# A change to a kernel

A Trainium2 kernel in raw Bass. Each change is traced through the code before it is run; then its result is given, and at the end why.

## The inputs

From the reference program:

~~~python
kernel_name = 'mk_adaln_ffn_d1_seqx_r8_ca1eb2'
~~~

The reference program's inputs, by name, type and shape:

~~~text
x: float32 [64, 32, 512]
cond_128: float32 [64, 128]
L0_cond_W0: float32 [128, 128]
L0_cond_b0: float32 [128]
L0_cond_W1: float32 [128, 128]
L0_cond_b1: float32 [128]
L0_cond_W2: float32 [128, 8]
L0_cond_b2: float32 [8]
L0_cond_weight: float32 [8, 32, 32, 1]
L0_cond_bias_k: float32 [8, 32]
L0_ffn_w_gate: float32 [256, 512]
L0_ffn_s_wgate: float32 [256]
L0_ffn_w_up: float32 [256, 512]
L0_ffn_s_wup: float32 [256]
L0_ffn_w_down: float32 [512, 256]
L0_ffn_s_wdown: float32 [512]
L0_ffn_inv_gate: float32 [512]
L0_ffn_inv_up: float32 [512]
L0_ffn_inv_inter: float32 [256]
~~~

## The kernel

This version passes the check below. Lines that stand in the diff are not repeated here, as marked.

~~~python
from contextlib import ExitStack
import concourse.bass as bass
from concourse import mybir
ALU = mybir.AluOpType
ACT = mybir.ActivationFunctionType
AX_X = mybir.AxisListType.X
F32 = mybir.dt.float32
BF16 = mybir.dt.bfloat16
FP16 = mybir.dt.float16
U16 = mybir.dt.uint16
I32 = mybir.dt.int32
FP16_ONE = 0x3C00
BF16_ONE = 0x3F80
P = 128
QMAX = 127.0
SCALE_FLOOR = 1e-08
SWIGLU_LIMIT = 10.0
HALF_OFFSET = 1536.0
ROUND_MAGIC = 1.5 * 2.0**23 + float(0x6600)
LAG = dict(mix=0, y=0, xs=1, amax=2, scale=2, quant=2, turn=3, qT=3, gate_up=3, gate=4, silu=4, siluw=4, up=4,
           inter=4, xi=4, amax_i=5, scale_i=5, quant_i=5, turn_i=6, qiT=6, down=6, res=6)
DEPTH = max(LAG.values())
SCALE_I_SLOT = LAG["scale_i"] - LAG["scale"]
def cond_columns(HID, B, K):
    at, where = 0, {}
    for name, n in (("emb", B), ("w0", HID), ("w1", HID), ("w2", K), ("b0", 1), ("b1", 1)):
        where[name] = (at, at + n)
        at += n
    return where, at
def top_half(ap):
    return ap.bitcast(BF16).rearrange("p (n two) -> p n two", two=2)[:, :, 1]
def low_fp16(ap):
    return ap.bitcast(FP16).rearrange("p (n two) -> p n two", two=2)[:, :, 0]
def adaln_ffn_kernel(nc: bass.Bass, x, cond_pack, b2, mix_stack, ident, w_gate_up, w_down, rows, out):
    ROWS, H = x.shape
    B, K = b2.shape
    C = ROWS // B
    G = P // C
    T = ROWS // P
    I = w_down.shape[0]
    HC, IC = H // P, I // P
    HID = P
    cols, cond_width = cond_columns(HID, B, K)
    WARM_COLUMNS = 256
# ... lines 45 to 54 stand in the diff
    out_tiles = out.rearrange("(t p) h -> t p h", p=P)
    with ExitStack() as ctx:
        def sb(name, shape, dt=F32):
            return ctx.enter_context(nc.sbuf_tensor(name, shape, dt))
        def sem(name):
            return ctx.enter_context(nc.semaphore(name))
        cond = sb("cond", [P, cond_width])
        b2_sb = sb("b2_sb", [B, K])
        mix = sb("mix", [STACK, MIX_WIDTH])
        eyes = sb("eyes", [P, 2 * P], U16)
        eye16 = eyes[:, 0:P].bitcast(FP16)
        eye_bf = eyes[0:B, P:P + B].bitcast(BF16)
        wgu = sb("wgu", [P, PARTS, HC, 2 * I])
        wd = sb("wd", [P, PARTS, IC, H])
        row_sb = sb("row_sb", [P, rows.shape[0]])
        swd = row_sb[:, 0:H]
        inv_gu = row_sb[:, H:3 * H].rearrange("p (n h) -> p n h", n=2)
        swg, swu, inv_i = (row_sb[:, 3 * H + n * I:3 * H + (n + 1) * I] for n in range(3))
        ones = sb("ones", [P, 1])
        h1 = sb("h1", [HID, B])
# ... lines 75 to 91 stand in the diff
        xs = sb("xs", [P, XS_BUFS, 2, H])
        qT = sb("qT", [P, 2, 2 * HC, P], BF16)
        glu = sb("glu", [P, 2, I])
        inter = sb("inter", [P, 2, I], BF16)
        xi = sb("xi", [P, XI_BUFS, I])
        qiT = sb("qiT", [P, 2, IC, P], BF16)
        res = sb("res", [P, RES_BUFS, H])
        amax = sb("amax", [P, SLOTS, 3])
        scales = sb("scales", [P, SLOTS, 3, 4])
        rscales = sb("rscales", [P, SLOTS, 3, 4])
        def gu_scale(of, c, half):
            return of[:, c, 0, half:half + 1]
        def inter_scale(of, c):
            return of[:, c + SCALE_I_SLOT, 1, 0:1]
        bank = ctx.enter_context(nc.psum_tensor("bank", [P, 8, 512], F32))
        mix_ps = [bank[:, 0, :], bank[:, 1, :]]
        tr_ps = [bank[:, 2 + b, :].bitcast(FP16) for b in range(2)]
        gu_ps = [bank[:, 4, :], bank[:, 5, :]]
# ... lines 110 to 123 stand in the diff
        eye_in = sem("eye_in")
        wgu_in = [sem("wgu_first_in"), sem("wgu_second_in")]
        wd_in = sem("wd_in")
        swd_in = sem("swd_in")
        inv_in = sem("inv_in")
        glu_rows_in = sem("glu_rows_in")
        x_in = [sem(f"x_in_{t}") for t in range(T)]
        h_mm = sem("h_mm")
        h_act = sem("h_act")
# ... lines 133 to 161 stand in the diff
        qg_done = sem("qg_done")
        qu_done = sem("qu_done")
        tr_done = sem("tr_done")
        qT_done = sem("qT_done")
        gu_done = sem("gu_done")
        gate_done = sem("gate_done")
        silu_done = sem("silu_done")
        siluw_done = sem("siluw_done")
        up_done = sem("up_done")
        inter_done = sem("inter_done")
        xi_done = sem("xi_done")
        amax_i_done = sem("amax_i_done")
        qi_done = sem("qi_done")
        tri_done = sem("tri_done")
        qiT_done = sem("qiT_done")
        down_done = sem("down_done")
        res_done = sem("res_done")
        last_down_done = sem("last_down_done")
        last_res_done = sem("last_res_done")
        last_stored = sem("last_stored")
        def wait_tile(eng, s, c):
            if c >= 0:
                eng.wait_ge(s, c + 1)
        def has(s, stage):
            return 0 <= s - LAG[stage] < T
        def rscales_ready(eng, slot):
            eng.wait_ge(rscale_done, slot + 1)
        def wgu_rows(n):
            return slice(n * HC // WGU_LOADS, (n + 1) * HC // WGU_LOADS)
        def spare(c):
            return c >= T - 4 and c % 2 == 1
        LAST_HALVES = (slice(0, H // 2), slice(H // 2, H))
        def down_bank(c):
# ... lines 195 to 227 stand in the diff
                wait_tile(sp, res_done, c)
                sp.dma_start(out_tiles[c], res[:, c % RES_BUFS, :]).then_inc(out_stored[c % RES_BUFS], 16)
            for n, half in enumerate(LAST_HALVES):
                sp.wait_ge(last_res_done, n + 1)
                sp.dma_start(out_tiles[T - 1][:, half], res[:, (T - 1) % RES_BUFS, half]).then_inc(last_stored, 16)
            for b in range(RES_BUFS):
                sp.wait_ge(out_stored[b], 16 * len(range(b, T - 1, RES_BUFS)))
            sp.wait_ge(last_stored, 16 * len(LAST_HALVES))
# ... lines 236 to 244 stand in the diff
                flag = pool.value_load(split_flag[0:1, 0:1], min_val=0, max_val=2**31 - 1)
                with pool.If(flag != 0):
                    for part in range(1, PARTS):
                        if part > 1:
                            pool.wait_ge(wgu_split, part - 1)
                        whole, rest = (wgu[:, n].rearrange("p c n -> p (c n)") for n in (part - 1, part))
                        nc.gpsimd.tensor_tensor(rest, whole, top_half(whole), ALU.subtract).then_inc(wgu_split, 1)
                pool.end_ifs()
            for s in range(T + DEPTH):
                if has(s, "siluw"):
                    c = s - LAG["siluw"]
                    if c == 0:
                        pool.wait_ge(glu_rows_in, 16)
                    wait_tile(pool, silu_done, c)
                    nc.gpsimd.tensor_tensor(glu[:, c % 2, :], glu[:, c % 2, :], swu, ALU.mult).then_inc(siluw_done, 1)
                if has(s, "xs"):
                    c = s - LAG["xs"]
                    halves = 1 if c == 0 else 2
                    wait_tile(pool, y_done, c)
                    wait_tile(pool, tr_done, c - XS_BUFS)
                    nc.gpsimd.tensor_tensor(xs[:, c % XS_BUFS, 0:halves],
                                            y[:, c % Y_BUFS, :].unsqueeze(1).broadcast_to((P, halves, H)),
                                            inv_gu[:, 0:halves], ALU.mult).then_inc(xs_done, 1)
                    if c == 2:
                        split_wgu()
                if has(s, "xi"):
                    c = s - LAG["xi"]
                    wait_tile(pool, inter_done, c)
                    wait_tile(pool, tri_done, c - XI_BUFS)
# ... lines 274 to 280 stand in the diff
                act.wait_ge(h_mm, n + 1)
# ... lines 282 to 317 stand in the diff
                    nc.scalar.activation(glu[:, c % 2, :], glu[:, c % 2, :], ACT.Silu).then_inc(silu_done, 1)
                if has(s, "qiT"):
                    c = s - LAG["qiT"]
                    wait_tile(act, tri_done, c)
# ... lines 322 to 328 stand in the diff
                    nc.scalar.activation(qT[:, c % 2].rearrange("p c n -> p (c n)"), tr_ps[c % 2], ACT.Copy,
                                         bias=-HALF_OFFSET).then_inc(qT_done, 1)
                if has(s, "y"):
                    evict_y(s - LAG["y"])
                if has(s, "quant"):
# ... lines 334 to 341 stand in the diff
                    nc.scalar.activation(xi[:, c % XI_BUFS, :], xi[:, c % XI_BUFS, :], ACT.Copy, bias=ROUND_MAGIC,
# ... lines 343 to 390 stand in the diff
                        dve.wait_ge(glu_rows_in, 16)
                    wait_tile(dve, gu_done, c)
                    nc.vector.scalar_tensor_tensor(out=glu[:, c % 2, :], in0=gu_ps[c % 2][:, 0:I], scalar=gu_scale(scales, c, 0),
                                                   in1=swg, op0=ALU.mult, op1=ALU.mult).then_inc(gate_done, 1)
                if has(s, "amax"):
                    c = s - LAG["amax"]
                    wait_tile(dve, xs_done, c)
                    nc.vector.tensor_reduce(amax[:, c, 0:2], xs[:, c % XS_BUFS], AX_X, ALU.max,
                                            apply_absolute_value=True).then_inc(amax_done, 1)
                if has(s, "amax_i"):
                    c = s - LAG["amax_i"]
# ... lines 402 to 421 stand in the diff
                    nc.vector.scalar_tensor_tensor(out=up_ps[c % 2], in0=gu_ps[c % 2][:, I:2 * I], scalar=gu_scale(scales, c, 1),
                                                   in1=glu[:, c % 2, :], op0=ALU.mult, op1=ALU.mult).then_inc(up_done, 1)
                if has(s, "inter"):
                    c = s - LAG["inter"]
                    wait_tile(dve, up_done, c)
                    wait_tile(dve, xi_done, c - 2)
                    nc.vector.tensor_scalar(inter[:, c % 2, :], up_ps[c % 2], SWIGLU_LIMIT, -SWIGLU_LIMIT,
                                            ALU.min, ALU.max).then_inc(inter_done, 1)
                if has(s, "res") and s - LAG["res"] < T - 1:
                    c = s - LAG["res"]
                    wait_tile(dve, down_done, c)
                    if c >= RES_BUFS:
                        dve.wait_ge(out_stored[c % RES_BUFS], 16 * (c // RES_BUFS))
# ... lines 435 to 446 stand in the diff
                dve.wait_ge(last_down_done, n + 1)
                nc.vector.scalar_tensor_tensor(out=res[:, b, half], in0=mix_ps[n][:, half], scalar=inter_scale(scales, T - 1),
                                               in1=x_sb[:, T - 1, half], op0=ALU.mult, op1=ALU.add).then_inc(last_res_done, 1)
        @block.tensor
        def _(pe):
            def part(name):
                return cond[:, cols[name][0]:cols[name][1]]
            def keep_warm(times):
                for _ in range(times):
                    nc.tensor.matmul(warm_ps, cond[:, 0:P], cond[:, 0:WARM_COLUMNS], start=True, stop=True)
            pe.wait_ge(cond_in, 16)
            nc.tensor.matmul(h_ps[0], part("w0"), part("emb"), start=True, stop=True).then_inc(h_mm, 1)
            pe.wait_ge(h_act, 1)
# ... lines 460 to 481 stand in the diff
                        pe.wait_ge(blocks_dve, n + 1)
                        pe.wait_ge(blocks_act, n + 1)
                pe.wait_ge(x_in[c], 16)
# ... lines 485 to 504 stand in the diff
                        wait_tile(pe, qiT_done, c - 1)
                        rounded = low_fp16(xi[:, c % XI_BUFS, :])
# ... lines 507 to 519 stand in the diff
                                last = nc.tensor.matmul(down_bank(c), qiT[:, c % 2, i, :], top_half(wd[:, n, i]),
                                                        start=(n == 0 and i == 0), stop=(n == PARTS - 1 and i == IC - 1))
                        last.then_inc(down_done, 1)
                    if has(s, "gate_up"):
                        c = s - LAG["gate_up"]
                        b = c % 2
                        if c == 0:
                            for n in range(WGU_LOADS):
                                pe.wait_ge(wgu_in[n], 16)
# ... lines 529 to 534 stand in the diff
                                for h in range(HC):
                                    last = nc.tensor.matmul(gu_ps[b][:, half * I:(half + 1) * I], qT[:, b, half * HC + h, :],
                                                            top_half(wgu[:, n, h])[:, half * I:(half + 1) * I],
                                                            start=(n == 0 and h == 0), stop=(n == parts - 1 and h == HC - 1))
                        last.then_inc(gu_done, 1)
                wait_tile(pe, qiT_done, T - 1)
                wait_tile(pe, res_done, T - 3)
                for m, cut in enumerate(LAST_HALVES):
                    for n in range(PARTS):
                        for i in range(IC):
                            last = nc.tensor.matmul(mix_ps[m][:, cut], qiT[:, (T - 1) % 2, i, :], top_half(wd[:, n, i])[:, cut],
# ... lines 546 to 559 stand in the diff
                steps(1)
            with pe.Else():
                steps(PARTS)
            pe.end_ifs()
def build(nc, arrays, out_shape):
    args = [nc.dram_tensor(name, a.shape, mybir.dt.from_np(a.dtype), kind="ExternalInput").ap()
            for name, a in arrays.items()]
    args.append(nc.dram_tensor("out", out_shape, F32, kind="ExternalOutput").ap())
    adaln_ffn_kernel(nc, *args)
def kernel(x, cond_128, L0_cond_W0, L0_cond_b0, L0_cond_W1, L0_cond_b1, L0_cond_W2, L0_cond_b2, L0_cond_weight,
           L0_cond_bias_k, L0_ffn_w_gate, L0_ffn_s_wgate, L0_ffn_w_up, L0_ffn_s_wup, L0_ffn_w_down, L0_ffn_s_wdown,
           L0_ffn_inv_gate, L0_ffn_inv_up, L0_ffn_inv_inter):
    import numpy as np
    import concourse.bacc as bacc
    from concourse.bass_utils import run_bass_kernel_spmd
    B, C, H = x.shape
    K = L0_cond_W2.shape[1]
    mix = np.concatenate([np.asarray(L0_cond_weight).reshape(K, C * C), np.asarray(L0_cond_bias_k)], axis=1)
    identities = np.zeros((P, 2 * P), np.uint16)
    identities[np.arange(P), np.arange(P)] = FP16_ONE
    identities[np.arange(P), P + np.arange(P)] = BF16_ONE
    arrays = {
        "x": np.asarray(x).reshape(B * C, H),
        "cond_pack": np.concatenate([np.asarray(cond_128).T, L0_cond_W0, L0_cond_W1, L0_cond_W2,
                                     np.asarray(L0_cond_b0)[:, None], np.asarray(L0_cond_b1)[:, None]], axis=1),
        "b2": np.tile(np.asarray(L0_cond_b2)[None, :], (B, 1)),
        "mix_stack": np.tile(mix, (96 // K, 1)),
        "ident": identities,
        "w_gate_up": np.concatenate([np.asarray(L0_ffn_w_gate).T, np.asarray(L0_ffn_w_up).T], axis=1),
        "w_down": np.asarray(L0_ffn_w_down).T,
        "rows": np.concatenate([L0_ffn_s_wdown, L0_ffn_inv_gate, L0_ffn_inv_up, L0_ffn_s_wgate, L0_ffn_s_wup,
                                L0_ffn_inv_inter]),
    }
    arrays = {name: np.ascontiguousarray(a) for name, a in arrays.items()}
    nc = bacc.Bacc("TRN2", target_bir_lowering=False, num_devices=1)
    build(nc, arrays, (B * C, H))
    r = run_bass_kernel_spmd(nc, [arrays], core_ids=[0])
    return r.results[0]["out"].reshape(B, C, H)
~~~

## The check

Each version is built for the chip and then run in the instruction-level simulator with its race detector on. The run must end, and the outputs must be finite and agree with the reference within bounds. A version can fail by a data race, a semaphore race, a deadlock, NaN or inf, wrong values, a read of memory that it has not written, or a refusal by the build. The simulator fills memory that was never written with NaN and refuses most reads of bytes that still belong to an earlier tile. The race detector takes semaphore waits and drains, with what follows from them, as order. Queue order serves between TensorE's matmuls and transposes, except in the row-tile case below; on another engine it does not order a compute instruction's write after an earlier compute instruction's read, whatever the distance. It also counts as data races, when nothing orders them, two engines on one PSUM bank and 32-partition quadrant, reads included; two matmuls from different row tiles of one tiling mode into one bank and quadrant; and two Pool instructions in which different Q7 cores both read or both write the same 16 partitions, the cores being counted from each operand's start partition. A wait on an engine's compute instruction covers its earlier compute instructions. Most reads of SBUF or PSUM bytes last written under another tensor's name are refused, padding included.

## Change 1, to the kernel above

~~~diff
--- before.py
+++ after.py
@@ -45,10 +45,12 @@
     WGU_LOADS = 2
     BLOCK_SHARES = ((0, 2), (2, T))
     OG = P // C
+    EARLY = BLOCK_SHARES[0][1] * G
     PARTS = 3
     QUAD = 32
     STACK = PARTS * QUAD
     MIX_WIDTH = C * C + C
+    MIX_CUT = MIX_WIDTH // 2
     SLOTS = T + SCALE_I_SLOT
     XS_BUFS, Y_BUFS, RES_BUFS, XI_BUFS = 3, 3, 3, 3
     x_tiles = x.rearrange("(t p) h -> t p h", p=P)
@@ -75,17 +77,15 @@
         h2 = sb("h2", [HID, B])
         logits = sb("logits", [B, K])
         neg_max = sb("neg_max", [B, 1])
-        exps = sb("exps", [B, K])
-        exp_sum = sb("exp_sum", [B, 1])
-        exp_rsum = sb("exp_rsum", [B, 1])
-        att = sb("att", [B, PARTS, K])
-        att_stack = sb("att_stack", [B, PARTS, QUAD // K, K], BF16)
+        exps = sb("exps", [B, QUAD // K, K])
+        sum_rows = sb("sum_rows", [STACK, C], BF16)
         attT = sb("attT", [STACK, B], BF16)
         blocks_all = sb("blocks_all", [P, T, G, C])
         bias_col = sb("bias_col", [P, T])
+        norm_col = sb("norm_col", [P, T])
         low_sum = sb("low_sum", [P, WGU_LOADS])
         split_flag = sb("split_flag", [1, 1], I32)
-        low_out = sb("low_out", [P, WGU_LOADS, HC * 2 * I // WGU_LOADS], BF16)
+        low_out = sb("low_out", [P, HC * 2 * I // WGU_LOADS], BF16)
         warm = sb("warm", [1, 3])
         x_sb = sb("x_sb", [P, T, H])
         y = sb("y", [P, Y_BUFS, H], BF16)
@@ -110,14 +110,17 @@
         up_ps = [bank[:, 4 + b, 0:I] for b in range(2)]
         tri_ps = bank[:, 6, :].bitcast(FP16)
         down_ps = bank[:, 7, :]
-        agg_ps = bank[:, 4, :].rearrange("p (n b) -> p n b", b=B)
+        first_agg_ps = bank[:, 2, 64:64 + C // OG * EARLY].rearrange("p (n b) -> p n b", b=EARLY)
+        SLIDES = C + OG - 1
+        slid_agg_ps = bank[:, 3:8, :].rearrange("p m (n b) -> p (m n) b", b=B)
         h_ps = [bank[:, 0, 0:B], bank[:, 1, 0:B]]
         logit_ps = bank[0:B, 2, 0:K]
-        attT_ps = bank[0:STACK, 3, 0:B // 2].bitcast(BF16)
-        bias_ps = bank[:, 0, 0:T]
-        flag_ps = bank[0:1, 7, 0:1]
+        attT_ps = bank[0:STACK, 1, WARM_COLUMNS:WARM_COLUMNS + B // 2].bitcast(BF16)
+        bias_ps = bank[:, 1, 512 - 2 * T:512 - T]
+        sum_ps = bank[:, 1, 512 - T:]
+        flag_ps = bank[0:1, 3, 0:1]
         spare_down_ps = bank[:, 0, :]
-        warm_ps = bank[:, 6, 0:WARM_COLUMNS]
+        warm_ps = bank[:, 1, 0:WARM_COLUMNS]
         cond_in = sem("cond_in")
         b2_in = sem("b2_in")
         mix_in = sem("mix_in")
@@ -133,29 +136,37 @@
         logit_mm = sem("logit_mm")
         softmax_step = sem("softmax_step")
         exp_done = sem("exp_done")
-        mix_low_step = sem("mix_low_step")
-        stack_step = sem("stack_step")
+        mix_dve_step = sem("mix_dve_step")
+        mix_pool_step = sem("mix_pool_step")
+        part_done = sem("part_done")
         attT_mm = sem("attT_mm")
         attT_done = sem("attT_done")
         agg_mm = sem("agg_mm")
+        slid_agg_mm = sem("slid_agg_mm")
         blocks_dve = sem("blocks_dve")
         blocks_act = sem("blocks_act")
         bias_mm = sem("bias_mm")
         bias_done = sem("bias_done")
         ones_done = sem("ones_done")
-        stack_zeroed = sem("stack_zeroed")
+        exps_zeroed = sem("exps_zeroed")
+        sum_rows_set = sem("sum_rows_set")
+        norm_done = sem("norm_done")
         blocks_zeroed = sem("blocks_zeroed")
         amax_set = sem("amax_set")
-        low_done = sem("low_done")
+        low_first_done = sem("low_first_done")
+        low_second_done = sem("low_second_done")
         flag_mm = sem("flag_mm")
         flag_done = sem("flag_done")
         wgu_split = sem("wgu_split")
-        wd_step = sem("wd_step")
+        wd_pool_step = sem("wd_pool_step")
+        wd_dve_step = sem("wd_dve_step")
         out_stored = [sem(f"out_stored_{b}") for b in range(RES_BUFS)]
         mix_done = sem("mix_done")
         y_done = sem("y_done")
         xs_done = sem("xs_done")
         xs_up_done = sem("xs_up_done")
+        qT_up_done = sem("qT_up_done")
+        amax_up_done = sem("amax_up_done")
         amax_done = sem("amax_done")
         scale_done = sem("scale_done")
         rscale_done = sem("rscale_done")
@@ -195,33 +206,50 @@
             return spare_down_ps if spare(c) else down_ps
         def wd_flat(part):
             return wd[:, part].rearrange("p c n -> p (c n)")
-        def place_blocks(copy, share, pairs):
-            first, end = BLOCK_SHARES[share]
-            for m, s in pairs:
-                src = agg_ps[m * C:(m + 1) * C].rearrange("p n (t s) -> p t n s", s=G)[:, first:end, :, s]
-                dst = blocks_all[s * C:(s + 1) * C, first:end, s, :].rearrange("p t (n m) -> p t n m", m=OG)[:, :, :, m]
-                last = copy(dst, src)
+        def place_first_blocks(copy, quarters):
+            first, end = BLOCK_SHARES[0]
+            for m in quarters:
+                for s in range(G):
+                    src = first_agg_ps[m * C:(m + 1) * C].rearrange("p n (t s) -> p t n s", s=G)[:, :, :, s]
+                    dst = blocks_all[s * C:(s + 1) * C, first:end, s, :].rearrange("p t (n m) -> p t n m", m=OG)[:, :, :, m]
+                    last = copy(dst, src)
             return last
-        dve_pairs = [(m, s) for m in range(2) for s in range(G)]
-        act_pairs = [(m, s) for m in range(2, OG) for s in range(G)]
+        def place_other_blocks(copy, samples):
+            first, end = BLOCK_SHARES[1]
+            for s in samples:
+                src = slid_agg_ps[s * C:(s + 1) * C, OG - 1 - s:OG - 1 - s + C]
+                last = copy(blocks_all[s * C:(s + 1) * C, first:end, s, :],
+                            src.rearrange("p o (t s) -> p t o s", s=G)[:, first:end, :, s])
+            return last
+        def slid_quarters(n):
+            whole = [m for m in range(OG) if 0 <= n + m - (OG - 1) < C]
+            return [whole[0:1], whole[1:]] if whole[0] == 1 else [whole]
+        dve_quarters, act_quarters = range(0, 2), range(2, OG)
+        dve_samples, act_samples = range(0, G // 2), range(G // 2, G)
+        def low_halves(n):
+            flat = wgu[:, 0, wgu_rows(n)].rearrange("p c n -> p (c n)").bitcast(U16)
+            return flat.rearrange("p (n two) -> p n two", two=2)[:, :, 0]
         block = ctx.enter_context(nc.Block())
         @block.sync
         def _(sp):
             def load_x(t):
                 sp.dma_start(x_sb[:, t, :], x_tiles[t]).then_inc(x_in[t], 16)
-            sp.dma_start(cond[:], cond_pack).then_inc(cond_in, 16)
-            load_x(0)
-            sp.dma_start(b2_sb[:], b2).then_inc(b2_in, 16)
-            sp.dma_start(eyes[:], ident).then_inc(eye_in, 16)
-            sp.dma_start(row_sb[:, H:3 * H], rows[H:3 * H].partition_broadcast(P)).then_inc(inv_in, 16)
-            load_x(1)
-            for n in range(WGU_LOADS):
+            def load_wgu(n):
                 sp.dma_start(wgu[:, 0, wgu_rows(n)],
                              w_gate_up.rearrange("(c p) n -> p c n", p=P)[:, wgu_rows(n)]).then_inc(wgu_in[n], 16)
+            sp.dma_start(cond[:], cond_pack).then_inc(cond_in, 16)
+            sp.dma_start(mix[:], mix_stack).then_inc(mix_in, 16)
+            sp.dma_start(b2_sb[:], b2).then_inc(b2_in, 16)
+            load_x(0)
+            sp.dma_start(eyes[:], ident).then_inc(eye_in, 16)
+            sp.dma_start(wd[:, 0], w_down.rearrange("(c p) n -> p c n", p=P)).then_inc(wd_in, 16)
+            sp.dma_start(row_sb[:, 0:H], rows[0:H].partition_broadcast(P)).then_inc(swd_in, 16)
+            load_x(1)
+            load_wgu(0)
+            sp.dma_start(row_sb[:, H:3 * H], rows[H:3 * H].partition_broadcast(P)).then_inc(inv_in, 16)
+            load_wgu(1)
             load_x(2)
             sp.dma_start(row_sb[:, 3 * H:], rows[3 * H:].partition_broadcast(P)).then_inc(glu_rows_in, 16)
-            sp.dma_start(wd[:, 0], w_down.rearrange("(c p) n -> p c n", p=P)).then_inc(wd_in, 16)
-            sp.dma_start(row_sb[:, 0:H], rows[0:H].partition_broadcast(P)).then_inc(swd_in, 16)
             for t in range(3, T):
                 load_x(t)
             for c in range(T - 1):
@@ -236,9 +264,21 @@
         @block.gpsimd
         def _(pool):
             nc.gpsimd.memset(ones[:], 1.0).then_inc(ones_done, 1)
-            nc.gpsimd.memset(att_stack[:], 0.0).then_inc(stack_zeroed, 1)
+            nc.gpsimd.memset(exps[:], 0.0).then_inc(exps_zeroed, 1)
             nc.gpsimd.memset(amax[:], 1.0).then_inc(amax_set, 1)
             nc.gpsimd.memset(blocks_all[:], 0.0).then_inc(blocks_zeroed, 1)
+            pool.wait_ge(mix_in, 16)
+            for n in range(2):
+                rest = mix[0:(2 - n) * QUAD, MIX_CUT:]
+                if n:
+                    pool.wait_ge(mix_pool_step, 1)
+                nc.gpsimd.tensor_tensor(rest, rest, top_half(rest), ALU.subtract).then_inc(mix_pool_step, 1)
+            pool.wait_ge(mix_pool_step, 2)
+            pool.wait_ge(wd_in, 16)
+            pool.wait_ge(swd_in, 16)
+            nc.gpsimd.tensor_tensor(wd[:, 0], wd[:, 0], swd.unsqueeze(1).broadcast_to((P, IC, H)), ALU.mult).then_inc(wd_pool_step, 1)
+            pool.wait_ge(wd_pool_step, 1)
+            nc.gpsimd.tensor_tensor(wd_flat(1), wd_flat(0), top_half(wd_flat(0)), ALU.subtract).then_inc(wd_pool_step, 1)
             pool.wait_ge(inv_in, 16)
             def split_wgu():
                 pool.wait_ge(flag_done, 1)
@@ -274,7 +314,6 @@
                     nc.gpsimd.tensor_tensor(xi[:, c % XI_BUFS, :], inter[:, c % 2, :], inv_i, ALU.mult).then_inc(xi_done, 1)
         @block.scalar
         def _(act):
-            act.dma_start(mix[:], mix_stack).then_inc(mix_in, 16)
             act.wait_ge(ones_done, 1)
             nc.scalar.activation(warm[:, 0:1], ones[0:1, :], ACT.Gelu)
             for n, (h, bias) in enumerate(((h1, "b0"), (h2, "b1"))):
@@ -282,36 +321,39 @@
                 nc.scalar.activation(h[:], h_ps[n], ACT.Gelu, bias=cond[:, cols[bias][0]:cols[bias][1]]).then_inc(h_act, 1)
             nc.scalar.activation(warm[:, 1:2], ones[0:1, :], ACT.Exp)
             act.wait_ge(softmax_step, 2)
-            nc.scalar.activation(exps[:], logits[:], ACT.Exp, bias=neg_max[:], accum_out=exp_sum[:]).then_inc(exp_done, 1)
+            act.wait_ge(exps_zeroed, 1)
+            nc.scalar.activation(exps[:, 0, :], logits[:], ACT.Exp, bias=neg_max[:]).then_inc(exp_done, 1)
             nc.scalar.activation(warm[:, 2:3], ones[0:1, :], ACT.Silu)
             act.wait_ge(agg_mm, 1)
             act.wait_ge(blocks_zeroed, 1)
-            place_blocks(nc.scalar.copy, 0, act_pairs).then_inc(blocks_act, 1)
-            place_blocks(nc.scalar.copy, 1, act_pairs[0:3])
+            place_first_blocks(nc.scalar.copy, act_quarters).then_inc(blocks_act, 1)
+            act.wait_ge(slid_agg_mm, 1)
+            place_other_blocks(nc.scalar.copy, act_samples).then_inc(blocks_act, 1)
+            act.wait_ge(norm_done, 1)
             act.wait_ge(bias_done, 1)
             def evict_y(c):
                 wait_tile(act, mix_done, c)
                 wait_tile(act, xs_done, c - Y_BUFS)
                 if c == Y_BUFS:
                     act.wait_ge(xs_up_done, 1)
-                nc.scalar.activation(y[:, c % Y_BUFS, :], mix_ps[c % 2], ACT.Identity,
+                nc.scalar.activation(y[:, c % Y_BUFS, :], mix_ps[c % 2], ACT.Identity, scale=norm_col[:, c:c + 1],
                                      bias=bias_col[:, c:c + 1]).then_inc(y_done, 1)
-            def sum_low_halves(n):
-                act.wait_ge(wgu_in[n], 16)
-                halves = wgu[:, 0, wgu_rows(n)].rearrange("p c n -> p (c n)").bitcast(U16).rearrange("p (n two) -> p n two", two=2)
-                nc.scalar.activation(low_out[:, n], halves[:, :, 0], ACT.Copy, accum_out=low_sum[:, n:n + 1]).then_inc(low_done, 1)
             def quantise(c, half, done):
                 nc.scalar.activation(xs[:, c % XS_BUFS, half, :], xs[:, c % XS_BUFS, half, :], ACT.Copy, bias=ROUND_MAGIC,
                                      scale=gu_scale(rscales, c, half)).then_inc(done, 1)
             evict_y(0)
-            place_blocks(nc.scalar.copy, 1, act_pairs[3:5])
             evict_y(1)
-            place_blocks(nc.scalar.copy, 1, act_pairs[5:]).then_inc(blocks_act, 1)
-            for n in range(WGU_LOADS):
-                sum_low_halves(n)
+            act.wait_ge(wgu_in[1], 16)
+            nc.scalar.activation(low_out[:], low_halves(1), ACT.Copy, accum_out=low_sum[:, 1:2]).then_inc(low_second_done, 1)
+            rscales_ready(act, 0)
+            quantise(0, 0, qg_done)
             act.wait_ge(flag_mm, 1)
             nc.scalar.copy(split_flag[:].bitcast(F32), flag_ps).then_inc(flag_done, 1)
-            for s in range(2, T + DEPTH):
+            wait_tile(act, tr_done, 0)
+            nc.scalar.activation(qT[:, 0, 0:HC].rearrange("p c n -> p (c n)"), tr_ps[0][:, 0:H], ACT.Copy,
+                                 bias=-HALF_OFFSET).then_inc(qT_done, 1)
+            evict_y(2)
+            for s in range(3, T + DEPTH):
                 if has(s, "silu"):
                     c = s - LAG["silu"]
                     wait_tile(act, gate_done, c)
@@ -322,7 +364,7 @@
                     wait_tile(act, down_done, c - 2)
                     nc.scalar.activation(qiT[:, c % 2].rearrange("p c n -> p (c n)"), tri_ps[:, 0:I], ACT.Copy,
                                          bias=-HALF_OFFSET).then_inc(qiT_done, 1)
-                if has(s, "qT"):
+                if has(s, "qT") and s > LAG["qT"]:
                     c = s - LAG["qT"]
                     wait_tile(act, tr_done, c)
                     wait_tile(act, gu_done, c - 2)
@@ -334,8 +376,7 @@
                     c = s - LAG["quant"]
                     rscales_ready(act, c)
                     quantise(c, 0, qg_done)
-                    if c > 0:
-                        quantise(c, 1, qu_done)
+                    quantise(c, 1, qu_done)
                 if has(s, "quant_i"):
                     c = s - LAG["quant_i"]
                     rscales_ready(act, c + SCALE_I_SLOT)
@@ -343,48 +384,66 @@
                                          scale=inter_scale(rscales, c)).then_inc(qi_done, 1)
         @block.vector
         def _(dve):
-            rest = mix[0:2 * QUAD, :]
-            low = mix[0:QUAD, :]
-            early = 2 * MIX_WIDTH // 3
+            def scale_slot(slot):
+                if slot < T:
+                    wait_tile(dve, amax_done, slot)
+                if 0 <= slot - SCALE_I_SLOT < T:
+                    wait_tile(dve, amax_i_done, slot - SCALE_I_SLOT)
+                nc.vector.tensor_scalar(scales[:, slot, :, 0:2], amax[:, slot, :].unsqueeze(1).broadcast_to((P, 2, 3)),
+                                        1.0 / QMAX, SCALE_FLOOR, ALU.mult, ALU.max).then_inc(scale_done, 1)
+                dve.wait_ge(scale_done, slot + 1)
+                nc.vector.reciprocal(rscales[:, slot, :, 0:2], scales[:, slot, :, 0:2]).then_inc(rscale_done, 1)
+            for n in range(PARTS):
+                nc.vector.memset(sum_rows[n * QUAD:(n + 1) * QUAD], 0.0 if n else 1.0).then_inc(sum_rows_set, 1)
+            rest = mix[0:2 * QUAD, 0:MIX_CUT]
+            low = mix[0:QUAD, 0:MIX_CUT]
             dve.wait_ge(mix_in, 16)
-            nc.vector.tensor_tensor(rest, rest, top_half(rest), ALU.subtract).then_inc(mix_low_step, 1)
+            nc.vector.tensor_tensor(rest, rest, top_half(rest), ALU.subtract).then_inc(mix_dve_step, 1)
             dve.wait_ge(logit_mm, 1)
             dve.wait_ge(b2_in, 16)
             nc.vector.tensor_tensor(logits[:], logit_ps, b2_sb[:], ALU.add).then_inc(softmax_step, 1)
             dve.wait_ge(softmax_step, 1)
             nc.vector.tensor_reduce(neg_max[:], logits[:], AX_X, ALU.max, negate=True).then_inc(softmax_step, 1)
-            dve.wait_ge(mix_low_step, 1)
-            nc.vector.tensor_tensor(low[:, :early], low[:, :early], top_half(low[:, :early]), ALU.subtract).then_inc(mix_low_step, 1)
+            dve.wait_ge(mix_dve_step, 1)
+            nc.vector.tensor_tensor(low, low, top_half(low), ALU.subtract).then_inc(mix_dve_step, 1)
             dve.wait_ge(exp_done, 1)
-            nc.vector.reciprocal(exp_rsum[:], exp_sum[:]).then_inc(softmax_step, 1)
-            dve.wait_ge(softmax_step, 3)
-            nc.vector.tensor_scalar(att[:, 0, :], exps[:], exp_rsum[:], None, ALU.mult).then_inc(softmax_step, 1)
-            dve.wait_ge(softmax_step, 4)
-            dve.wait_ge(stack_zeroed, 1)
-            for part in range(PARTS):
-                if part:
-                    dve.wait_ge(stack_step, 2 * part)
-                if part < PARTS - 1:
-                    nc.vector.tensor_tensor(att[:, part + 1, :], att[:, part, :], top_half(att[:, part, :]),
-                                            ALU.subtract).then_inc(stack_step, 1)
-                nc.vector.tensor_copy(att_stack[:, :, part, :],
-                                      top_half(att[:, part, :]).unsqueeze(1).broadcast_to((B, PARTS, K))).then_inc(stack_step, 1)
-            nc.vector.tensor_tensor(low[:, early:], low[:, early:], top_half(low[:, early:]), ALU.subtract).then_inc(mix_low_step, 1)
+            for part in range(1, PARTS):
+                if part > 1:
+                    dve.wait_ge(part_done, part - 1)
+                nc.vector.tensor_tensor(exps[:, part, :], exps[:, part - 1, :], top_half(exps[:, part - 1, :]),
+                                        ALU.subtract).then_inc(part_done, 1)
             dve.wait_ge(attT_mm, 1)
             nc.vector.tensor_copy(attT[:], attT_ps).then_inc(attT_done, 1)
-            dve.wait_ge(bias_mm, 1)
-            nc.vector.tensor_copy(bias_col[:], bias_ps).then_inc(bias_done, 1)
             dve.wait_ge(agg_mm, 1)
             dve.wait_ge(blocks_zeroed, 1)
-            place_blocks(nc.vector.tensor_copy, 0, dve_pairs).then_inc(blocks_dve, 1)
-            place_blocks(nc.vector.tensor_copy, 1, dve_pairs[0:4])
+            place_first_blocks(nc.vector.tensor_copy, dve_quarters).then_inc(blocks_dve, 1)
+            dve.wait_ge(bias_mm, 1)
+            nc.vector.reciprocal(norm_col[:], sum_ps).then_inc(norm_done, 1)
+            dve.wait_ge(norm_done, 1)
+            nc.vector.tensor_tensor(bias_col[:], bias_ps, norm_col[:], ALU.mult).then_inc(bias_done, 1)
+            dve.wait_ge(slid_agg_mm, 1)
+            place_other_blocks(nc.vector.tensor_copy, dve_samples).then_inc(blocks_dve, 1)
             dve.wait_ge(inv_in, 16)
             wait_tile(dve, y_done, 0)
             nc.vector.tensor_tensor(xs[:, 0, 1, :], y[:, 0, :], inv_gu[:, 1, :], ALU.mult).then_inc(xs_up_done, 1)
-            place_blocks(nc.vector.tensor_copy, 1, dve_pairs[4:]).then_inc(blocks_dve, 1)
+            dve.wait_ge(amax_set, 1)
             dve.wait_ge(xs_up_done, 1)
-            dve.wait_ge(amax_set, 1)
-            for s in range(2, T + DEPTH):
+            nc.vector.tensor_reduce(amax[:, 0, 1:2], xs[:, 0, 1, :], AX_X, ALU.max,
+                                    apply_absolute_value=True).then_inc(amax_up_done, 1)
+            wait_tile(dve, xs_done, 0)
+            nc.vector.tensor_reduce(amax[:, 0, 0:1], xs[:, 0, 0, :], AX_X, ALU.max,
+                                    apply_absolute_value=True).then_inc(amax_done, 1)
+            dve.wait_ge(amax_up_done, 1)
+            scale_slot(0)
+            rscales_ready(dve, 0)
+            nc.vector.tensor_scalar(xs[:, 0, 1, :], xs[:, 0, 1, :], gu_scale(rscales, 0, 1), ROUND_MAGIC,
+                                    ALU.mult, ALU.add).then_inc(qu_done, 1)
+            dve.wait_ge(wgu_in[0], 16)
+            nc.vector.tensor_reduce(low_sum[:, 0:1], low_halves(0), AX_X, ALU.max).then_inc(low_first_done, 1)
+            wait_tile(dve, tr_done, 0)
+            nc.vector.tensor_scalar(qT[:, 0, HC:2 * HC].rearrange("p c n -> p (c n)"), tr_ps[0][:, H:2 * H], -HALF_OFFSET, None,
+                                    ALU.add).then_inc(qT_up_done, 1)
+            for s in range(3, T + DEPTH):
                 if has(s, "gate"):
                     c = s - LAG["gate"]
                     if c == 0:
@@ -402,20 +461,8 @@
                     wait_tile(dve, xi_done, c)
                     nc.vector.tensor_reduce(amax[:, c + SCALE_I_SLOT, 2:3], xi[:, c % XI_BUFS, :], AX_X, ALU.max,
                                             apply_absolute_value=True).then_inc(amax_i_done, 1)
-                slot = s - LAG["scale"]
-                if slot < SLOTS:
-                    if has(s, "amax"):
-                        wait_tile(dve, amax_done, s - LAG["amax"])
-                    if has(s, "amax_i"):
-                        wait_tile(dve, amax_i_done, s - LAG["amax_i"])
-                    nc.vector.tensor_scalar(scales[:, slot, :, 0:2], amax[:, slot, :].unsqueeze(1).broadcast_to((P, 2, 3)),
-                                            1.0 / QMAX, SCALE_FLOOR, ALU.mult, ALU.max).then_inc(scale_done, 1)
-                    dve.wait_ge(scale_done, slot + 1)
-                    nc.vector.reciprocal(rscales[:, slot, :, 0:2], scales[:, slot, :, 0:2]).then_inc(rscale_done, 1)
-                if s == LAG["quant"]:
-                    rscales_ready(dve, 0)
-                    nc.vector.tensor_scalar(xs[:, 0, 1, :], xs[:, 0, 1, :], gu_scale(rscales, 0, 1), ROUND_MAGIC,
-                                            ALU.mult, ALU.add).then_inc(qu_done, 1)
+                if s - LAG["scale"] < SLOTS:
+                    scale_slot(s - LAG["scale"])
                 if has(s, "up"):
                     c = s - LAG["up"]
                     wait_tile(dve, siluw_done, c)
@@ -435,12 +482,8 @@
                     nc.vector.scalar_tensor_tensor(out=res[:, c % RES_BUFS, :], in0=down_bank(c), scalar=inter_scale(scales, c),
                                                    in1=x_sb[:, c, :], op0=ALU.mult, op1=ALU.add).then_inc(res_done, 1)
                 if s == 3:
-                    dve.wait_ge(wd_in, 16)
-                    dve.wait_ge(swd_in, 16)
-                    nc.vector.tensor_tensor(wd[:, 0], wd[:, 0], swd.unsqueeze(1).broadcast_to((P, IC, H)), ALU.mult).then_inc(wd_step, 1)
-                if s in (4, 5):
-                    dve.wait_ge(wd_step, s - 3)
-                    nc.vector.tensor_tensor(wd_flat(s - 3), wd_flat(s - 4), top_half(wd_flat(s - 4)), ALU.subtract).then_inc(wd_step, 1)
+                    dve.wait_ge(wd_pool_step, 2)
+                    nc.vector.tensor_tensor(wd_flat(2), wd_flat(1), top_half(wd_flat(1)), ALU.subtract).then_inc(wd_dve_step, 1)
             b = (T - 1) % RES_BUFS
             dve.wait_ge(out_stored[b], 16 * ((T - 1) // RES_BUFS))
             for n, half in enumerate(LAST_HALVES):
@@ -460,22 +503,32 @@
             nc.tensor.matmul(h_ps[1], part("w1"), h1[:], start=True, stop=True).then_inc(h_mm, 1)
             pe.wait_ge(h_act, 2)
             nc.tensor.matmul(logit_ps, h2[:], part("w2"), start=True, stop=True).then_inc(logit_mm, 1)
-            keep_warm(3)
-            pe.wait_ge(stack_step, 2 * PARTS - 1)
+            keep_warm(2)
+            pe.wait_ge(part_done, PARTS - 1)
             pe.wait_ge(eye_in, 16)
-            nc.tensor.transpose(attT_ps, att_stack[:].rearrange("b p a k -> b (p a k)"), eye_bf).then_inc(attT_mm, 1)
+            for n in range(PARTS):
+                last = nc.tensor.transpose(attT_ps[n * QUAD:(n + 1) * QUAD, :], top_half(exps[:].rearrange("b a k -> b (a k)")),
+                                           eye_bf)
+            last.then_inc(attT_mm, 1)
             pe.wait_ge(attT_done, 1)
-            pe.wait_ge(mix_low_step, 3)
+            pe.wait_ge(mix_dve_step, 2)
+            pe.wait_ge(mix_pool_step, 2)
+            for n in range(C // OG):
+                last = nc.tensor.matmul(first_agg_ps[:, n, :], top_half(mix[:, n * P:(n + 1) * P]), attT[:, 0:EARLY],
+                                        start=True, stop=True)
+            last.then_inc(agg_mm, 1)
+            pe.wait_ge(sum_rows_set, PARTS)
             for b in range(G):
                 samples = attT[:].rearrange("p (t s) -> p t s", s=G)[:, :, b]
-                last = nc.tensor.matmul(bias_ps[b * C:(b + 1) * C, :], top_half(mix[:, C * C:]), samples,
-                                        start=True, stop=True)
+                nc.tensor.matmul(bias_ps[b * C:(b + 1) * C, :], top_half(mix[:, C * C:]), samples, start=True, stop=True)
+                last = nc.tensor.matmul(sum_ps[b * C:(b + 1) * C, :], sum_rows[:], samples, start=True, stop=True)
             last.then_inc(bias_mm, 1)
-            for n in range(C // OG):
-                last = nc.tensor.matmul(agg_ps[:, n, :], top_half(mix[:, n * P:(n + 1) * P]), attT[:], start=True, stop=True)
-            last.then_inc(agg_mm, 1)
-            keep_warm(1)
-            pe.wait_ge(bias_done, 1)
+            for n in range(SLIDES):
+                for quarters in slid_quarters(n):
+                    at = n + quarters[0] - (OG - 1)
+                    last = nc.tensor.matmul(slid_agg_ps[quarters[0] * C:(quarters[-1] + 1) * C, n, EARLY:],
+                                            top_half(mix[:, at * C:(at + len(quarters)) * C]), attT[:, EARLY:], start=True, stop=True)
+            last.then_inc(slid_agg_mm, 1)
             def mix_tile(c):
                 for n, (at, _) in enumerate(BLOCK_SHARES):
                     if c == at:
@@ -485,20 +538,22 @@
                 wait_tile(pe, y_done, c - 2)
                 nc.tensor.matmul(mix_ps[c % 2], blocks_all[:, c].rearrange("p s o -> p (s o)"), x_sb[:, c, :],
                                  start=True, stop=True).then_inc(mix_done, 1)
+            def turn_tile(c):
+                wait_tile(pe, qT_done, c - 2)
+                if c == 2:
+                    pe.wait_ge(qT_up_done, 1)
+                for half, done in enumerate((qg_done, qu_done)):
+                    wait_tile(pe, done, c)
+                    rounded = low_fp16(xs[:, c % XS_BUFS, half, :])
+                    for h in range(HC):
+                        at = (half * HC + h) * P
+                        last = nc.tensor.transpose(tr_ps[c % 2][:, at:at + P], rounded[:, h * P:(h + 1) * P], eye16)
+                last.then_inc(tr_done, 1)
             AHEAD = LAG["gate_up"]
             def steps(parts):
                 for s in range(AHEAD, T + DEPTH):
-                    if has(s, "turn"):
-                        c = s - LAG["turn"]
-                        b = c % 2
-                        wait_tile(pe, qT_done, c - 2)
-                        for half, done in enumerate((qg_done, qu_done)):
-                            wait_tile(pe, done, c)
-                            rounded = low_fp16(xs[:, c % XS_BUFS, half, :])
-                            for h in range(HC):
-                                at = (half * HC + h) * P
-                                last = nc.tensor.transpose(tr_ps[b][:, at:at + P], rounded[:, h * P:(h + 1) * P], eye16)
-                        last.then_inc(tr_done, 1)
+                    if has(s, "turn") and s > AHEAD:
+                        turn_tile(s - LAG["turn"])
                     if has(s, "turn_i"):
                         c = s - LAG["turn_i"]
                         wait_tile(pe, qi_done, c)
@@ -507,13 +562,14 @@
                         for i in range(IC):
                             last = nc.tensor.transpose(tri_ps[:, i * P:(i + 1) * P], rounded[:, i * P:(i + 1) * P], eye16)
                         last.then_inc(tri_done, 1)
-                    if has(s, "mix"):
+                    if has(s, "mix") and s > AHEAD:
                         mix_tile(s)
                     if has(s, "down") and s - LAG["down"] < T - 1:
                         c = s - LAG["down"]
                         wait_tile(pe, qiT_done, c)
                         if c == 0:
-                            pe.wait_ge(wd_step, PARTS)
+                            pe.wait_ge(wd_pool_step, 2)
+                            pe.wait_ge(wd_dve_step, 1)
                         wait_tile(pe, res_done, c - (2 if spare(c) or spare(c - 1) else 1))
                         for n in range(PARTS):
                             for i in range(IC):
@@ -529,6 +585,8 @@
                             if parts > 1:
                                 pe.wait_ge(wgu_split, PARTS - 1)
                         wait_tile(pe, qT_done, c)
+                        if c == 0:
+                            pe.wait_ge(qT_up_done, 1)
                         wait_tile(pe, inter_done, c - 2)
                         for half in range(2):
                             for n in range(parts):
@@ -546,14 +604,17 @@
                                                     start=(n == 0 and i == 0), stop=(n == PARTS - 1 and i == IC - 1))
                     last.then_inc(last_down_done, 1)
             mix_tile(0)
+            pe.wait_ge(bias_done, 1)
             mix_tile(1)
-            keep_warm(2)
             mix_tile(2)
-            pe.wait_ge(low_done, WGU_LOADS)
+            turn_tile(0)
+            pe.wait_ge(low_first_done, 1)
+            pe.wait_ge(low_second_done, 1)
             pe.wait_ge(ones_done, 1)
             for n in range(WGU_LOADS):
                 last = nc.tensor.matmul(flag_ps, low_sum[:, n:n + 1], ones[:], start=(n == 0), stop=(n == WGU_LOADS - 1))
             last.then_inc(flag_mm, 1)
+            mix_tile(AHEAD)
             pe.wait_ge(flag_done, 1)
             flag = pe.value_load(split_flag[0:1, 0:1], min_val=0, max_val=2**31 - 1)
             with pe.If(flag == 0):
~~~

### Trace

**Step 1. The diff, hunk by hunk.**
- Constants: `EARLY`, `MIX_CUT`.
- Buffers: `exps` becomes `[B, QUAD//K, K]`. `sum_rows` and `norm_col` are new. `att`, `att_stack`, `exp_sum` and `exp_rsum` go. `low_out` shrinks.
- PSUM: `first_agg_ps` in bank 2, `slid_agg_ps` in banks 3 to 7; attT, bias, sum and warm in bank 1; flag in bank 3.
- Semaphores: `mix_dve_step`, `mix_pool_step`, `part_done`, `slid_agg_mm`, `norm_done`, `qT_up_done`, `amax_up_done`, the low and wd steps.
- Block placement becomes two functions with `slid_quarters`.
- SP: loads reordered; mix loaded here.
- Pool: zeroes `exps`, splits half of mix, scales and splits wd.
- ACT: unnormalised exp, `scale=norm_col`, tile 0's quant and half of its qT moved before the loop, loop from 3.
- DVE: `scale_slot`, norm, tile 0 peeled, the other half of qT, last wd part.
- PE: three transposes, early and slid aggregates, `turn_tile(0)` and `mix_tile(AHEAD)` peeled.

**Step 2. Sizes.** The old `agg_ps` puts C/OG blocks of B columns in one bank. The code fits C = 32, B = 64, so G = OG = 4, T = 16, EARLY = 8. `tr_ps[c % 2]` is one bank as fp16, 1024 columns; with `2 * HC * P` columns used, HC = 4 and H = 512. `MIX_WIDTH` = 1056 and `MIX_CUT` = 528. K = 8 would make four slots per quadrant.

**Step 3. exps and attT.** Does anything read an unwritten slot? Pool zeroes all four; ACT has `act.wait_ge(exps_zeroed, 1)`, then writes slot 0. DVE waits `exp_done` and writes slots 1 and 2, with `part_done` between them. PE waits `part_done` 2, which carries the earlier writes with it. Each transpose has K = 64 from row 0 and writes 32 partitions at 0, 32 or 64: three column tiles, one row tile, and 64 two-byte columns in aligned pairs, so each lands in place. `attT_ps` is bank 1; PE waits `attT_done` before writing that bank again. The warm matmuls precede the transposes on PE, after `h_act` 2 has released `h_ps[1]`.

**Step 4. Normalisation.** `sum_rows` is 1.0 on rows 0:32 and 0.0 on 32:96, so `sum_ps` holds the sum of the three exp parts per sample, over one quadrant's copy. `norm_col` is its reciprocal, and `bias_col` is bias times norm with one PSUM input only. ACT waits `norm_done` and `bias_done` before `evict_y(0)`. The scaling is algebraically the old softmax. PE waits `bias_done` before `mix_tile(1)` rewrites bank 1; `mix_tile(0)` uses bank 0.

**Step 5. Mix split.** Pool takes columns 528 onward and DVE 0 to 527, disjoint. Each second pass waits for its first. PE waits for 2 on both semaphores.

**Step 6. First aggregate.** `first_agg_ps` occupies bank 2, columns 64 to 127. Logits were in bank 2 too; their DVE read precedes `part_done`. DVE reads partitions 0:64 and ACT 64:128, so their quadrants differ.

**Step 7. Slid aggregate.** n = 0 gives `[3]`, at 0, partitions 96:128. n = 2 gives `[1]` and `[2, 3]`. n = 16 gives all four. n = 32 gives `[0, 1, 2]`, at 29; n = 34 gives `[0]`, at 31. Partition block m holds o = n + m - 3, and `OG - 1 - s` starts sample s at o = 0. Columns 8:64 are written and t from 2 is read, so nothing unwritten is touched. 35 slots of 64 columns need 2240 of 2560. DVE reads samples 0 and 1, ACT 2 and 3: again different quadrants. `mix_tile(2)` waits for 2 on both block semaphores, which also releases bank 3 for `flag_ps`, and banks 4 to 7.

**Step 8. Tile 0 before the loops.** DVE makes `xs[:, 0, 1]`, reduces it after `xs_up_done`, reduces half 0 after `xs_done` 1, waits `amax_up_done`, and runs `scale_slot(0)`. DVE then increments `qu_done`; ACT quantises half 0 and increments `qg_done`. Can ACT's `qu_done` for tile 1 meet PE's wait for tile 0? ACT first waits `tr_done` 1, which PE raises only after that wait. It cannot.

Is there a cycle? `turn_tile(0)` needs qg and qu; these need y 0 and xs 0, not flag. The flag matmuls need both low sums, which ACT and DVE produce before waiting for `flag_mm` or `tr_done`. `mix_tile(3)` needs y 1. No cycle shows.

**Step 9. Eviction of the turned tile 0.** ACT:
`wait_tile(act, tr_done, 0)` and then an activation from `tr_ps[0][:, 0:H]`.
DVE:
`wait_tile(dve, tr_done, 0)` and then a tensor_scalar from `tr_ps[0][:, H:2 * H]`.
Do they meet in one bank? `tr_ps[0]` is `bank[:, 2, :].bitcast(FP16)`, 1024 fp16 columns in 2 KiB. Columns 0:512 are bytes 0 to 1023 and 512:1024 are bytes 1024 to 2047 of the same bank, both over all 128 partitions, hence all four quadrants.

Are they ordered? ACT increments `qT_done` and DVE `qT_up_done`; the printed waits on these stand in PE (`turn_tile` and gate_up). Before its read DVE waits on `wgu_in[0]` and `tr_done`; ACT waits on `flag_mm`, which needs `low_first_done`, and that DVE instruction precedes the DVE read rather than being it. No path runs from one read to the other. The printed lines between these points are complete.

The Trainium skill's PSUM page says ScalarE reading together with VectorE on one bank and quadrant raises a collision, even at disjoint columns. The check counts reads too.

**Step 10. Remaining places.** `low_sum` columns 0 and 1 have separate writers, both awaited by PE. wd parts 0 and 1 come from Pool, part 2 from DVE after `wd_pool_step` 2; PE waits for both. Loops from 3 drop only s = 2 work, which is peeled: `evict_y(2)`, tile 0's amax, scale and quant. `qT_up_done` is awaited at turn 2 and at gate_up 0.

**Step 11. Weighing.** Everything else traced closes. The one open fault is the unordered pair of reads in bank 2 by ScalarE and VectorE, released by the same `tr_done`. The values would come out right in the simulator without a detector, since both only read and write disjoint halves of `qT`. With the detector, the forecast is a PSUM bank conflict at tile 0's eviction, met on every schedule that leaves the pair unordered, and no printed wait orders it.

Verdict before the run: it fails with a data race (chance of passing: 6 in 100).

### Result

The version failed with a data race.

~~~text
PsumBankConflict: PSUM bank conflict (core 0): Activation READ(bank) and the earlier DVE READ(bank) both use PSUM bank 2, partitions 0-31, and nothing orders them: the earlier instruction is DVE instruction #30 and engine Activation is only synchronized with DVE instructions through #29.
Prior Instruction I-609 : DVE TensorScalarPtr wait:S[tr_done]>=1 out=[dt.bfloat16@qT_set+512:[[2048, 128], [1, 512]]] in=[dt.float16@bank_set+2560:[[8192, 128], [1, 512]], -1536] op0=AluOpType.add reverse0=False op1=AluOpType.bypass reverse1=False apply_transpose=False is_tensor_scalar_addr=False is_scalar_tensor_tensor=False is_tensor_tensor_scan=False negate_second_output=False  update:S[qT_up_done]++1
Current Instruction I-312 : ACT Activation wait:S[tr_done]>=1 out=[dt.bfloat16@qT_set:[[2048, 128], [1, 512]]] in=[dt.float16@bank_set+2048:[[8192, 128], [1, 512]], -1536, 1, 0] func=ActivationFunctionType.Copy  update:S[qT_done]++1
~~~

## Trying a fix

Step 9 found this fault: DVE #30 (I-609) and Activation I-312 are its two reads of bank 2, and #29 is the low_first_done reduction. ACT must wait on `qT_up_done`; DVE needs nothing from ACT after `tr_done`, so that direction closes no cycle.

~~~diff
--- before.py
+++ after.py
@@ -351,4 +351,5 @@
             nc.scalar.copy(split_flag[:].bitcast(F32), flag_ps).then_inc(flag_done, 1)
             wait_tile(act, tr_done, 0)
+            act.wait_ge(qT_up_done, 1)
             nc.scalar.activation(qT[:, 0, 0:HC].rearrange("p c n -> p (c n)"), tr_ps[0][:, 0:H], ACT.Copy,
                                  bias=-HALF_OFFSET).then_inc(qT_done, 1)
~~~

The semaphore has one increment, on the DVE read itself, so the new wait puts the whole read before ACT's read. Its DVE predecessors need only earlier ACT work, and `turn_tile(0)` needs `qg_done`, which ACT raises before this wait; no deadlock follows. Counts and space stay as they were. The run had stopped at tile 0, so a later fault or a wrong value may still be hidden; that is the main risk. Chance of passing: 86 in 100.

The patched version passed the check.

The pass confirms that ordering the two reads closes the conflict, and that no other fault the check catches was behind it; the patched version was not run on a chip. The patch cures the fault, giving up the overlap of the two reads. A wait on `qT_done` before DVE's read would also order them. "needs nothing from ACT after `tr_done`" holds only up to that read: the loop's `siluw_done` follows ACT's `silu_done`.

## Why change 1 failed

The rule comes from the check text and the Trainium skill's PSUM page: two engines on one PSUM bank and 32-partition quadrant need an order, reads included. In the passing kernel one ACT activation read the whole `tr_ps[c % 2]`, so no second reader existed. If the reads overlapped on a chip, they would collide: the page measured colliding readers mostly getting wrong data. This kernel's overlap was not run.

The trace in hindsight. Step 9 decided it and holds: it named the two instructions, the bank, the halves and the missing path. The recounts in steps 5 to 7 hold too at the sizes of step 2: 35 slots of 64 columns make 2240 of 2560, `MIX_CUT` is 528, `first_agg_ps` covers columns 64 to 127, and slide 32 starts at 29. The sizes in step 2 were inferred; the message's row of 2048 and run of 512 bear out HC = 4 and H = 512, but not B, C or K. Step 11's remark that values would come out right without a detector was not run. For the other steps the pass of the patched version shows that the check found no further fault, not that each argument in them is right.

To carry over. When two engines read or write PSUM, as in an eviction split between ScalarE and VectorE, check that their accesses lie in different banks or 32-partition quadrants, or that waits or drains order them; disjoint columns of one bank do not suffice.
